# A change to a kernel

A Trainium2 kernel in raw Bass. Each change is traced through the code before it is run; then its result is given, and at the end why.

## The inputs

From the reference program:

~~~python
kernel_name = 'mk_decoder_postln_d1_seqx_r2_c735e5'
~~~

The reference program's inputs, by name, type and shape:

~~~text
x: float32 [16, 224, 512]
ctx_1024: float32 [16, 750, 512]
L0_attn_Wq: float32 [32, 32]
L0_attn_Wk: float32 [32, 32]
L0_attn_Wv: float32 [32, 32]
L0_attn_Wu: float32 [512, 512]
L0_attn_bu: float32 [512]
L0_xattn_Wq: float32 [512, 512]
L0_xattn_bq: float32 [512]
L0_xattn_Wk: float32 [512, 512]
L0_xattn_bk: float32 [512]
L0_xattn_Wv: float32 [512, 512]
L0_xattn_bv: float32 [512]
L0_ffn_wf: float32 [512, 512]
L0_ffn_uf: float32 [512, 512]
L0_ffn_bf: float32 [512]
L0_ffn_wi: float32 [512, 512]
L0_ffn_ui: float32 [512, 512]
L0_ffn_bi: float32 [512]
L0_ffn_wc: float32 [512, 512]
L0_ffn_uc: float32 [512, 512]
L0_ffn_bc: float32 [512]
L0_ffn_wo: float32 [512, 512]
L0_ffn_uo: float32 [512, 512]
L0_ffn_bo: float32 [512]
L0_ffn_in_c: float32 [512]
~~~

## The kernel

This version passes the check below. Parts that the changes do not touch are left out, as marked.

~~~python
from contextlib import ExitStack
import numpy as np
import concourse.bass as bass
from concourse import mybir
F32 = mybir.dt.float32
F32R = mybir.dt.float32r
BF16 = mybir.dt.bfloat16
ALU = mybir.AluOpType
ACT = mybir.ActivationFunctionType
AX = mybir.AxisListType
B, T, D = 16, 224, 512
H, C = 16, 32
TC = 2
R = T // TC
KC = D // 128
TX = 750
XC, XR = 6, 125
XH = TX // 2
G = 4
NG = H // G
NEG = -1.0e30
EPS = 1e-5
def wait(eng, sem, value):
    if not (isinstance(value, int) and value <= 0):
        eng.wait_ge(sem, value)
def within(n, end):
    return not isinstance(n, int) or 0 <= n < end
def load_weight(sp, buffer, landed, dram):
    sp.dma_start(buffer[:], dram.rearrange("(k p) e -> p k e", p=128)).then_inc(landed, 16)
def self_attention(nc, io, x1, raw, raw_in):
    with ExitStack() as ctx:
        def sb(name, shape, dt=F32):
            return ctx.enter_context(nc.sbuf_tensor("a_" + name, shape, dt))
        def sem(name):
# ... lines 35 to 57 stand in the diff
        p0 = sb("p0", [R, 2, G, R])
        p1 = sb("p1", [R, 2, G, T])
        pt0 = sb("pt0", [R, 2, G, T])
# ... lines 61 to 67 stand in the diff
        veps = sb("veps", [R, TC, 1])
# ... lines 69 to 78 stand in the diff
        diag_in = sem("diag_in")
        bu_in = sem("bu_in")
        prep_id = sem("prep_id")
# ... lines 82 to 102 stand in the diff
        wu_done = sem("wu_done")
        r_done = sem("r_done")
        stats_done = sem("stats_done")
        mv_done = sem("mv_done")
        veps_done = sem("veps_done")
        rstd_done = sem("rstd_done")
# ... lines 109 to 114 stand in the diff
            return (pt0[:, g % 2, :, R:T], pt1[:, g % 2, :, :], pt0[:, g % 2, :, 0:R])[unit]
# ... lines 116 to 233 stand in the diff
                if not within(b, B):
                    return
# ... lines 236 to 242 stand in the diff
                for i in range(first, last):
# ... lines 244 to 274 stand in the diff
                steps(b // 2, b % 2)
            with pe.Fori(2, B // 2 - 1) as i:
                for odd in range(2):
                    steps(i, odd)
            for b in range(B - 2, B + 1):
                steps(b // 2, b % 2)
            for part in range(3):
                wu(B - 1, (B - 1) % 2, 1, part)
# ... lines 283 to 343 stand in the diff
                for odd in range(2):
                    steps(2 * i + odd, odd)
            for b in range(B - 2, B + 1):
# ... lines 347 to 373 stand in the diff
                if not within(n, STEPS):
# ... lines 375 to 399 stand in the diff
                for c in range(TC):
                    wait(dve, r_done, TC * b + c + 1)
                    dve.bn_stats(stats[:, c, :], r[:, c, :]).then_inc(stats_done, 1)
                for c in range(TC):
                    dve.wait_ge(prep_act, 1)
# ... lines 405 to 407 left out
                dve.tensor_scalar(veps[:, :, 0], mv[:, :, 1], EPS, None, ALU.add).then_inc(veps_done, 1)
            def norm(b):
                if not within(b, B):
                    return
                wait(dve, rstd_done, b + 1)
                wait(dve, stored, 16 * b)
# ... lines 414 to 451 stand in the diff
                for odd in range(2):
# ... lines 453 to 488 stand in the diff
            def power(b):
                if not within(b, B):
                    return
                wait(pool, veps_done, b + 1)
# ... lines 493 to 508 stand in the diff
                steps(b)
            steps(B - 1)
            steps(B)
            power(B - 1)
def cross_attention(nc, io, x1, x2, raw, raw_in):
    with ExitStack() as ctx:
        def sb(name, shape, dt=F32):
            return ctx.enter_context(nc.sbuf_tensor("x_" + name, shape, dt))
        def sem(name):
            return ctx.enter_context(nc.semaphore("x_" + name))
        identity = sb("identity", [128, 128])
# ... lines 520 to 528 left out
        wq, wk, wv = raw
# ... lines 530 to 548 left out
        smax = sb("smax", [R, TC])
# ... lines 550 to 564 left out
        ps_s = ctx.enter_context(nc.psum_tensor("x_ps_s", [128, 4, 512], F32))
        ps_g = ctx.enter_context(nc.psum_tensor("x_ps_g", [128, 2, 512], F32))
        ps_h = ctx.enter_context(nc.psum_tensor("x_ps_h", [128, 2, 512], F32))
# ... lines 568 to 570 left out
        prep_mm = sem("prep_mm")
# ... lines 572 to 589 left out
        s_done = sem("s_done")
        dot_done = sem("dot_done")
        rowbias_done = sem("rowbias_done")
        max_done = sem("max_done")
        biased_done = sem("biased_done")
        shift_done = sem("shift_done")
        exp_done = sem("exp_done")
        rinv_done = sem("rinv_done")
        pt_done = sem("pt_done")
# ... lines 599 to 604 left out
        r_done = sem("r_done")
# ... lines 606 to 611 left out
        block = ctx.enter_context(nc.Block())
        def pair(bank, k):
            return bank[:, k // 2, (k % 2) * T:(k % 2) * T + T]
        @block.sync
        def _(sp):
            def loads(b):
                wait(sp, x1b_done, b)
                wait(sp, x1t_done, b)
                wait(sp, rowbias_done, b)
                sp.dma_start(x1_raw[:], x1[b].rearrange("(c p) d -> p c d", p=R)).then_inc(x1_in, 16)
                wait(sp, ctl_done, KC * b)
                sp.dma_start(ct_raw[:], io["ct"][b].rearrange("(k p) t -> p k t", p=128)).then_inc(ct_in, 16)
                if within(b - 3, B):
                    store(b - 3)
                wait(sp, cxl_done, XC * b)
                sp.dma_start(cx_raw[:], io["cx"][b].rearrange("(c p) d -> p c d", p=XR)).then_inc(cx_in, 16)
            def store(b):
                sp.wait_ge(xn_done, TC * (b + 1))
                sp.dma_start(x2[b].rearrange("(c p) d -> p c d", p=R), xn[:]).then_inc(stored, 16)
            sp.dma_start(bv_all[:], io["xbv"].rearrange("(a d) -> a d", a=1).to_broadcast((R, D))).then_inc(bias_in, 16)
            with nc.allow_non_contiguous_dma(reason="biases by partition"):
                sp.dma_start(bq[:], io["xbq"].rearrange("(k p a) -> p k a", p=128, a=1)).then_inc(bias_in, 16)
                sp.dma_start(bk[:], io["xbk"].rearrange("(k p a) -> p k a", p=128, a=1)).then_inc(bias_in, 16)
# ... lines 635 to 645 left out
        def _(pe):
            pe.wait_ge(raw_in[0], 16)
            pe.wait_ge(raw_in[1], 16)
            for dk in range(KC):
                for k in range(KC):
                    mm = pe.matmul(ps_s[:, dk, :], wq[:, k, 128 * dk:128 * dk + 128], wk[:, k, :], start=(k == 0), stop=(k == KC - 1))
                mm.then_inc(prep_mm, 1)
# ... lines 653 to 659 left out
            for k in range(KC):
                mm = pe.matmul(ps_h[0:R, 0, 0:1], bk_all[:, k, :], bq[:, k, :], start=(k == 0), stop=(k == KC - 1))
            mm.then_inc(prep_mm, 1)
# ... lines 663 to 665 left out
            def x1_turn(b):
                wait(pe, x1_in, 16 * (b + 1))
                wait(pe, otl_done, b - 1)
                for k in range(KC):
                    for c in range(TC):
                        mm = pe.transpose(ps_g[:, k // 2, (k % 2) * T + c * R:(k % 2) * T + c * R + R],
                                          x1_raw[:, c, 128 * k:128 * k + 128], identity[0:R, 0:R])
                mm.then_inc(x1t_done, 1)
            def p_turn(b):
                wait(pe, exp_done, TC * (b + 1))
                for j in range(XC):
                    for c in range(TC):
                        mm = pe.transpose(ps_s[0:XR, j // 2, (j % 2) * T + c * R:(j % 2) * T + c * R + R],
# ... lines 679 to 703 left out
            def s(b):
                wait(pe, ztl_done, b + 1)
                wait(pe, ctl_done, KC * (b + 1))
                wait(pe, ptl_done, b)
                for c in range(TC):
                    i = 0
                    for z, x in ((zt_hi, ct_hi), (zt_hi, ct_lo), (zt_lo, ct_hi)):
                        for k in range(KC):
                            for half in range(2):
                                mm = pe.matmul(ps_s[0:R, 2 * c + half, 0:XH + 1], z[:, k, c * R:c * R + R],
                                               x[:, k, half * XH:half * XH + XH + 1], start=(i == 0), stop=(i == 3 * KC - 1))
                            i += 1
                    mm.then_inc(s_done, 1)
# ... lines 717 to 727 left out
            def step(b):
                if within(b - 1, B):
                    p_turn(b - 1)
                if within(b, B):
                    zt(b)
                if within(b - 1, B):
                    ot(b - 1)
                if within(b, B):
                    s(b)
                if within(b + 1, B):
                    x1_turn(b + 1)
                if within(b - 1, B):
                    out(b - 1)
# ... lines 741 to 786 left out
            def exp(b):
                wait(act, pt_done, b)
                wait(act, rinv_done, b)
                for c in range(TC):
                    wait(act, shift_done, TC * b + c + 1)
                    act.activation(p[:, c, :].rearrange("p (a t) -> p a t", a=2), ps_s[0:R, 2 * c:2 * c + 2, 0:XH],
                                   ACT.Exp, bias=shift[:, c:c + 1], accum_out=rsum[:, c:c + 1]).then_inc(exp_done, 1)
            def step(b):
                if within(b - 1, B):
                    pth(b - 1)
                if within(b, B):
                    if not (isinstance(b, int) and b == 0):
                        cth(b)
                    zth(b)
                if within(b - 1, B):
                    oth(b - 1)
                if within(b, B):
                    cxh(b)
                    exp(b)
                if within(b + 1, B):
                    x1th(b + 1)
# ... lines 808 to 870 left out
            def residual(b, odd):
                wait(dve, x1b_done, b + 1)
                for c in range(TC):
                    wait(dve, out_done, TC * b + c + 1)
                    dve.scalar_tensor_tensor(out=r[:, c, :], in0=ps_h[0:R, c, :], scalar=rinv[:, c:c + 1], in1=x1b[:, odd, c, :],
                                             op0=ALU.mult, op1=ALU.add).then_inc(r_done, 1)
# ... lines 877 to 896 left out
            def step(b, odd):
                if within(b - 1, B):
                    ptl(b - 1)
                if within(b, B):
                    row_bias(b)
                if within(b - 2, B):
                    statistics(b - 2)
                if within(b, B):
                    ztl(b)
                if within(b - 2, B):
                    norm(b - 2)
                if within(b - 1, B):
                    otl(b - 1)
                if within(b, B):
                    row_max(b)
                if within(b + 1, B):
                    x1tl(b + 1)
                if within(b - 1, B):
                    residual(b - 1, 1 - odd)
                if within(b, B):
                    inverse(b)
# ... lines 918 to 953 left out
            def step(b, odd):
                if within(b, B):
                    residual_bias(b, odd)
                    ctl(b)
                if within(b - 2, B):
                    power(b - 2)
                if within(b, B):
                    cxl(b)
# ... lines 962 to 968 left out
def feed_forward(nc, io, x2, out, raw, raw_in):
    with ExitStack() as ctx:
        c_hi = ctx.enter_context(nc.sbuf_tensor("f_c_hi", [128, KC, T], F32R))
        c_lo = ctx.enter_context(nc.sbuf_tensor("f_c_lo", [128, KC, T], F32R))
        identity = ctx.enter_context(nc.sbuf_tensor("f_identity", [128, 128], F32))
        wo, uo = (tuple(ctx.enter_context(nc.sbuf_tensor(f"f_{n}_{part}", [128, KC, D], F32R)) for part in ("hi", "lo"))
# ... lines 975 to 977 left out
def recurrence(nc, io, x2, identity, c_hi, c_lo, wo, uo, raw, raw_in):
    GATES = ("f", "i", "c")
    HC = KC // 2
    with ExitStack() as ctx:
        def sb(name, shape, dt=F32):
            return ctx.enter_context(nc.sbuf_tensor("f_" + name, shape, dt))
        def sem(name):
            return ctx.enter_context(nc.semaphore("f_" + name))
# ... lines 986 to 999 left out
        ps_x = ctx.enter_context(nc.psum_tensor("f_ps_x", [128, 2, 512], F32))
# ... lines 1001 to 1095 left out
            def step(b, more=True):
                x_part(b)
                if more:
                    x_turn(b + 1)
                c_part(b)
# ... lines 1101 to 1126 left out
            def step(b, more=True):
                if more:
                    xth(b + 1)
                gates(b)
# ... lines 1131 to 1177 left out
            def step(b, more=True):
                if more:
                    xtl(b + 1)
                state(b)
# ... lines 1182 to 1192 left out
def output_gate(nc, io, x2, out, identity, c_hi, c_lo, wo, uo):
    SLOTS = 4
    with ExitStack() as ctx:
        def sb(name, shape, dt=F32):
            return ctx.enter_context(nc.sbuf_tensor("o_" + name, shape, dt))
        def sem(name):
            return ctx.enter_context(nc.semaphore("o_" + name))
        bo_all = sb("bo_all", [R, D])
        mhalf = sb("mhalf", [R, TC, 1])
        base = sb("base", [R, TC, D])
# ... lines 1203 to 1213 left out
        ps_x = ctx.enter_context(nc.psum_tensor("o_ps_x", [128, 2, 2, 512], F32))
        ps_o = ctx.enter_context(nc.psum_tensor("o_ps_o", [128, 2, 2, 512], F32))
# ... lines 1216 to 1226 left out
        r_done = sem("r_done")
# ... lines 1228 to 1240 left out
            def store(n, s):
                sp.wait_ge(y_done, n + 1)
                sp.dma_start(out[n].rearrange("(c p) d -> p c d", p=R), y[:, s, :, :]).then_inc(stored[s], 16)
# ... lines 1244 to 1254 left out
        def _(pe):
            for q in range(TC):
                i = 0
                for cp, up in ((c_hi, 0), (c_hi, 1), (c_lo, 0)):
                    for k in range(KC):
                        mm = pe.matmul(ps_o[0:R, 0, q, :], cp[:, k, q * R:q * R + R], uo[up][:, k, :],
                                       start=(i == 0), stop=(i == 3 * KC - 1))
                        i += 1
            mm.then_inc(base_mm, 1)
            def turn(i, u):
# ... lines 1265 to 1269 left out
                for k in range(KC):
                    for q in range(TC):
                        mm = pe.transpose(ps_x[:, s, k // 2, (k % 2) * T + q * R:(k % 2) * T + q * R + R],
                                          x2_raw[:, u % SLOTS, q, 128 * k:128 * k + 128], identity[0:R, 0:R])
                mm.then_inc(xt_done, 1)
            def product(i, u):
# ... lines 1276 to 1280 left out
                for q in range(TC):
                    j = 0
                    for xp, wp in ((xt_hi, 0), (xt_hi, 1), (xt_lo, 0)):
                        for k in range(KC):
                            mm = pe.matmul(ps_o[0:R, s, q, :], xp[:, s, k, q * R:q * R + R], wo[wp][:, k, :],
                                           start=(j == 0), stop=(j == 3 * KC - 1))
                            j += 1
                mm.then_inc(o_done, 1)
# ... lines 1289 to 1298 left out
        def _(act):
            def xth(n, u):
# ... lines 1301 to 1304 left out
                for k in range(2):
                    a = act.activation(xt_hi[:, u % 2, 2 * k:2 * k + 2, :], ps_x[:, u % 2, k, 0:2 * T], ACT.Copy)
                a.then_inc(xth_done, 1)
            def tanh(n, u):
# ... lines 1309 to 1311 left out
                wait(act, r_done, n - 1)
# ... lines 1313 to 1319 left out
            with act.Fori(1, B // SLOTS - 1) as i:
# ... lines 1321 to 1323 left out
        def _(dve):
            dve.wait_ge(base_mm, 1)
            dve.wait_ge(bo_in, 16)
            dve.tensor_tensor(base[:], ps_o[0:R, 0, :, :], bo_all[:, :].rearrange("p (a d) -> p a d", a=1).to_broadcast((R, TC, D)),
                              ALU.add).then_inc(base_done, 1)
            dve.wait_ge(base_done, 1)
            def xtl(n, u):
# ... lines 1331 to 1334 left out
                for k in range(2):
                    v = dve.tensor_tensor(xt_lo[:, s, 2 * k:2 * k + 2, :], ps_x[:, s, k, 0:2 * T], xt_hi[:, s, 2 * k:2 * k + 2, :],
                                          ALU.subtract)
                v.then_inc(xtl_done, 1)
            def with_base(n, u):
# ... lines 1340 to 1343 left out
                dve.tensor_tensor(pre[:, u % 2, :, :], ps_o[0:R, u % 2, :, :], base[:], ALU.add).then_inc(pre_done, 1)
            def statistics(n, u):
# ... lines 1346 to 1348 left out
                wait(dve, r_done, n + 1)
# ... lines 1350 to 1358 left out
                dve.tensor_scalar(veps[:, s, :, 0], mv[:, s, :, 1], EPS, None, ALU.add).then_inc(veps_done, 1)
            def norm(n, u):
# ... lines 1361 to 1365 left out
                for q in range(TC):
                    v = dve.tensor_scalar(y[:, s, q, :], r[:, s, q, :], mv[:, s, q, 0:1], rstd[:, s, q, :], ALU.subtract, ALU.mult)
# ... lines 1368 to 1377 left out
            with dve.Fori(1, B // SLOTS - 1) as i:
# ... lines 1379 to 1383 left out
        def _(pool):
            pool.memset(mhalf[:], -0.5).then_inc(made, 1)
            pool.wait_ge(made, 1)
            def residual(n, u):
                wait(pool, h_done, n + 1)
                wait(pool, y_done, n - 1)
                pool.tensor_tensor(r[:, u % 2, :, :], h[:, u % 2, :, :], x2_raw[:, u, :, :], ALU.add).then_inc(r_done, 1)
# ... lines 1391 to 1394 left out
            def steps(i):
                for u in range(SLOTS):
                    residual(SLOTS * i + u, u)
                    power(SLOTS * i + u, u)
            steps(0)
            with pool.Fori(1, B // SLOTS) as i:
                steps(i)
def decoder(nc, io, out):
    x1 = nc.dram_tensor("x1_scratch", (B, T, D), F32, kind="Internal").ap()
    x2 = nc.dram_tensor("x2_scratch", (B, T, D), F32, kind="Internal").ap()
    with ExitStack() as ctx:
        raw = [ctx.enter_context(nc.sbuf_tensor(f"w_raw{i}", [128, KC, D], F32)) for i in range(3)]
        raw_in = [ctx.enter_context(nc.semaphore(f"w_raw_in{i}")) for i in range(3)]
        self_attention(nc, io, x1, raw, raw_in)
        cross_attention(nc, io, x1, x2, raw, raw_in)
        feed_forward(nc, io, x2, out, raw, raw_in)
def kernel(**inputs):
    from concourse import bacc
    from concourse.bass_utils import run_bass_kernel_spmd
# ... lines 1414 to 1420 stand in the diff
        "wk": a["L0_attn_Wk"],
        "wv": a["L0_attn_Wv"],
        "wu_t": a["L0_attn_Wu"].T,
        "bu": a["L0_attn_bu"],
# ... lines 1425 to 1437 left out
    arrays, io = {}, {}
    for name, array in laid_out.items():
        arrays["in_" + name] = np.ascontiguousarray(array)
        io[name] = nc.dram_tensor("in_" + name, array.shape, F32, kind="ExternalInput").ap()
    out = nc.dram_tensor("out", (B, T, D), F32, kind="ExternalOutput").ap()
    decoder(nc, io, out)
    result = run_bass_kernel_spmd(nc, [arrays], core_ids=[0])
    return result.results[0]["out"]
~~~

## The check

Each version is built for the chip and then run in the instruction-level simulator with its race detector on. The run must end, and the outputs must be finite and agree with the reference within bounds. A version can fail by a data race, a semaphore race, a deadlock, NaN or inf, wrong values, a read of memory that it has not written, or a refusal by the build. The simulator fills memory that was never written with NaN and refuses most reads of bytes that still belong to an earlier tile. The race detector takes semaphore waits and drains, with what follows from them, as order. Queue order serves between TensorE's matmuls and transposes, except in the row-tile case below; on another engine it does not order a compute instruction's write after an earlier compute instruction's read, whatever the distance. It also counts as data races, when nothing orders them, two engines on one PSUM bank and 32-partition quadrant, reads included; two matmuls from different row tiles of one tiling mode into one bank and quadrant; and two Pool instructions in which different Q7 cores both read or both write the same 16 partitions, the cores being counted from each operand's start partition. A wait on an engine's compute instruction covers its earlier compute instructions. Most reads of SBUF or PSUM bytes last written under another tensor's name are refused, padding included.

## Change 1, to the kernel above

~~~diff
--- before.py
+++ after.py
@@ -35,23 +35,21 @@
             return ctx.enter_context(nc.semaphore("a_" + name))
         identity = sb("identity", [128, 128])
         identity_b = sb("identity_b", [R, R], BF16)
-        mask = sb("mask", [R, G, R], BF16)
-        wq3 = sb("wq3", [C, 3, C])
-        wk3 = sb("wk3", [C, 3, C])
-        a_f = sb("a_f", [3 * C, 3 * C])
-        a_stack = sb("a_stack", [3 * C, 3 * C], F32R)
+        mask = sb("mask", [R, 2, R], BF16)
+        wq4 = sb("wq4", [C, G, C])
+        wk4 = sb("wk4", [C, G, C])
+        a_diag = sb("a_diag", [128, 128])
         wv_diag = sb("wv_diag", [128, 128])
         wu_raw = sb("wu_raw", [128, KC, D])
         w_hi = sb("w_hi", [128, KC, D], F32R)
         w_lo = sb("w_lo", [128, KC, D], F32R)
-        identity_r = sb("identity_r", [R, R], F32R)
-        bu_all = sb("bu_all", [R, D])
-        bu_hi = sb("bu_hi", [R, D], F32R)
-        bu_lo = sb("bu_lo", [R, D], F32R)
-        xs_raw = sb("xs_raw", [3 * C, NG, G, T])
-        xs = sb("xs", [3 * C, NG, G, T], F32R)
-        v_raw = sb("v_raw", [R, 2, NG, TC, 128])
-        zs = sb("zs", [3 * C, 2, G, T], F32R)
+        bu_raw = sb("bu_raw", [128, D])
+        bu_split = sb("bu_split", [128, D], F32R)
+        two_rows = sb("two_rows", [128, R])
+        two_rows_r = sb("two_rows_r", [128, R], F32R)
+        xt = sb("xt", [128, 2, NG, T])
+        xrow = sb("xrow", [R, 2, TC, D])
+        zs = sb("zs", [128, NG, T])
         nmax = sb("nmax", [R, 2, TC, G])
         rsum = sb("rsum", [R, 2, TC, G])
         rinv = sb("rinv", [R, 2, TC, G])
@@ -61,7 +59,6 @@
         pt1 = sb("pt1", [R, 2, G, R])
         yt_hi = sb("yt_hi", [128, 2, NG, T], F32R)
         yt_lo = sb("yt_lo", [128, 2, NG, T], F32R)
-        xres = sb("xres", [R, TC, D])
         r = sb("r", [R, TC, D])
         stats = sb("stats", [R, TC, 6])
         mv = sb("mv", [R, TC, 2])
@@ -69,10 +66,10 @@
         mhalf = sb("mhalf", [R, TC, 1])
         rstd = sb("rstd", [R, TC, 1])
         xn = sb("xn", [R, TC, D])
-        ps_s = ctx.enter_context(nc.psum_tensor("a_ps_s", [128, 3, 512], F32))
+        ps_s = ctx.enter_context(nc.psum_tensor("a_ps_s", [128, G, 512], F32))
         ps_t = ctx.enter_context(nc.psum_tensor("a_ps_t", [128, 2, 512], F32))
         ps_w = ctx.enter_context(nc.psum_tensor("a_ps_w", [128, 512], F32))
-        ps_y = ctx.enter_context(nc.psum_tensor("a_ps_y", [128, 2, 512], F32))
+        ps_z = ctx.enter_context(nc.psum_tensor("a_ps_z", [128, 512], F32))
         const_ready = sem("const_ready")
         w_in = sem("w_in")
         wu_in = sem("wu_in")
@@ -82,21 +79,17 @@
         prep_mm = sem("prep_mm")
         prep_act = sem("prep_act")
         prep_dve = sem("prep_dve")
-        xs_in = [sem(f"xs_in{i}") for i in range(NG)]
-        v_in = [sem(f"v_in{i}") for i in range(2 * NG)]
-        res_in = sem("res_in")
-        xh_done = sem("xh_done")
-        xl_done = sem("xl_done")
+        xt_in = [sem(f"xt_in{i}") for i in range(2)]
+        xrow_in = [sem(f"xrow_in{i}") for i in range(2)]
         z_done = sem("z_done")
-        zh_done = sem("zh_done")
-        zl_done = sem("zl_done")
+        zc_done = sem("zc_done")
         s_done = sem("s_done")
         max_done = sem("max_done")
         exp_done = sem("exp_done")
         rinv_done = sem("rinv_done")
         norm_done = sem("norm_done")
         t_done = sem("t_done")
-        pt_done = [sem(f"pt_done{i}") for i in range(3)]
+        pt_done = sem("pt_done")
         pv_done = sem("pv_done")
         yh_done = sem("yh_done")
         yl_done = sem("yl_done")
@@ -109,6 +102,7 @@
         xn_done = sem("xn_done")
         stored = sem("stored")
         STEPS = B * NG
+        PAIRS = STEPS // 2
         def unit_bank(unit):
             return ps_t[0:R, int(unit > 0), 0:G * R].rearrange("p (h t) -> p h t", h=G)
         def transposed(g, unit):
@@ -116,118 +110,97 @@
         block = ctx.enter_context(nc.Block())
         @block.sync
         def _(sp):
-            for j in range(3):
-                sp.dma_start(wq3[:, j, :], io["wq"]).then_inc(w_in, 16)
-                sp.dma_start(wk3[:, j, :], io["wk"]).then_inc(w_in, 16)
-            def loads(b, odd, g):
-                n = NG * b + g
-                if g == 3 and within(b - 2, B):
-                    wait(sp, r_done, TC * (b - 2))
-                wait(sp, xl_done, n - 3)
-                for j in range(3):
-                    sp.dma_start(xs_raw[C * j:C * j + C, g, :, :],
-                                 io["xt"][b, :, G * g:G * g + G, :]).then_inc(xs_in[g], 16)
-                if g == 3 and within(b - 2, B):
-                    residual_input(b - 2)
-                if g == 0 and within(b - 4, B):
-                    store(b - 4)
-                if g >= 2:
-                    values(b, odd, g - 2)
-                elif within(b - 1, B):
-                    values(b - 1, 1 - odd, g + 2)
-            def values(b, odd, g):
-                wait(sp, pv_done, NG * b + g - 2 * NG + 1)
-                sp.dma_start(v_raw[:, odd, g, :, :], io["x"][b, :, 128 * g:128 * g + 128]
-                             .rearrange("(c p) d -> p c d", p=R)).then_inc(v_in[NG * odd + g], 16)
-            def residual_input(b):
-                sp.dma_start(xres[:], io["x"][b].rearrange("(c p) d -> p c d", p=R)).then_inc(res_in, 16)
+            def columns(b, odd):
+                if not within(b, B):
+                    return
+                wait(sp, s_done, 2 * NG * (b - 1))
+                sp.dma_start(xt[:, odd, :, :], io["xt"][b].rearrange("(g p) t -> p g t", p=128)).then_inc(xt_in[odd], 16)
+            def rows(b, odd):
+                if not within(b, B):
+                    return
+                wait(sp, r_done, TC * (b - 1))
+                sp.dma_start(xrow[:, odd, :, :], io["x"][b].rearrange("(c p) d -> p c d", p=R)).then_inc(xrow_in[odd], 16)
             def store(b):
+                if not within(b, B):
+                    return
                 sp.wait_ge(xn_done, TC * (b + 1))
                 sp.dma_start(x1[b].rearrange("(c p) d -> p c d", p=R), xn[:]).then_inc(stored, 16)
-            for g in range(2):
-                loads(0, 0, g)
+            def step(b, odd):
+                columns(b + 1, 1 - odd)
+                rows(b, odd)
+                store(b - 2)
+            for j in range(G):
+                sp.dma_start(wq4[:, j, :], io["wq"]).then_inc(w_in, 16)
+                sp.dma_start(wk4[:, j, :], io["wk"]).then_inc(w_in, 16)
+            columns(0, 0)
             load_weight(sp, wu_raw, wu_in, io["wu_t"])
             sp.wait_ge(const_ready, 1)
             for g in range(G):
                 sp.dma_start(wv_diag[C * g:C * g + C, C * g:C * g + C], io["wv"]).then_inc(diag_in, 16)
-            sp.dma_start(bu_all[:], io["bu"].rearrange("(a d) -> a d", a=1).to_broadcast((R, D))).then_inc(bu_in, 16)
-            for n in range(2, 4 * NG):
-                loads(n // NG, n // NG % 2, n % NG)
+            sp.wait_ge(const_ready, 2)
+            for row in (0, 32):
+                sp.dma_start(bu_raw[row:row + 1, :], io["bu"].rearrange("(a d) -> a d", a=1)).then_inc(bu_in, 16)
+            for b in range(2):
+                step(b, b)
             for i, name in enumerate(("xwq", "xwk", "xwv_t")):
                 load_weight(sp, raw[i], raw_in[i], io[name])
-            with sp.Fori(2, B // 2) as i:
+            with sp.Fori(1, B // 2 - 1) as i:
                 for odd in range(2):
-                    for g in range(NG):
-                        loads(2 * i + odd, odd, g)
-            values(B - 1, 1, 2)
-            values(B - 1, 1, 3)
-            store(B - 4)
-            for b in (B - 2, B - 1):
-                sp.wait_ge(r_done, TC * b)
-                residual_input(b)
-                store(b - 1)
-            store(B - 1)
+                    step(2 * i + odd, odd)
+            for b in range(B - 2, B + 2):
+                step(b, b % 2)
             sp.wait_ge(stored, 16 * B)
         @block.tensor
         def _(pe):
-            pe.wait_ge(const_ready, 5)
-            pe.wait_ge(w_in, 6 * 16)
-            pe.matmul(ps_y[0:3 * C, 0, 0:3 * C], wq3[:, :, :], wk3[:, :, :], start=True, stop=True).then_inc(prep_mm, 1)
-            def z(n, g, half):
+            pe.wait_ge(const_ready, 8)
+            pe.wait_ge(w_in, 2 * G * 16)
+            pe.matmul(ps_z[:, 0:128], wq4[:, :, :], wk4[:, :, :], start=True, stop=True).then_inc(prep_mm, 1)
+            def z(m, odd, j, landed):
+                if not within(m, PAIRS):
+                    return
+                wait(pe, xt_in[odd], 16 * landed)
+                wait(pe, yl_done, 2 * m - 4)
+                wait(pe, zc_done, m)
+                pe.matmul(ps_z[:, 0:2 * T], a_diag[:], xt[:, odd, 2 * j:2 * j + 2, :], start=True, stop=True).then_inc(z_done, 1)
+            def s(n, m, odd, g, half):
                 if not within(n, STEPS):
                     return
                 if half == 0:
-                    wait(pe, xl_done, n + 1)
-                wait(pe, zl_done, 2 * (n - 1) + half + 1)
-                bank = 1 - half
-                if bank == 0:
-                    wait(pe, yl_done, n - 4)
-                pe.matmul(ps_y[0:3 * C, bank, 0:2 * T], a_stack[:], xs[:, g, 2 * half:2 * half + 2, :],
-                          start=True, stop=True).then_inc(z_done, 1)
-            def s(n, g, banks):
-                if not within(n, STEPS):
-                    return
-                if 0 in banks:
-                    wait(pe, zl_done, 2 * (n + 1))
-                for bank in banks:
-                    wait(pe, exp_done, 3 * (n - 1) + bank + 1)
-                    if bank < 2:
-                        for h in range(2):
-                            pe.matmul(ps_s[0:R, bank, h * T:h * T + T], zs[:, g % 2, 2 * bank + h, R:T],
-                                      xs[:, g, 2 * bank + h, :], start=(h == 0), stop=False, skip_group_check=True)
-                        diagonal = ps_s[0:R, bank, 0:2 * T].rearrange("p (h t) -> p h t", h=2)[:, :, R:T]
-                        pe.matmul(diagonal, identity_b[:], mask[:, 0:2, :], start=False, stop=True,
-                                  skip_group_check=True).then_inc(s_done, 1)
-                    else:
-                        for h in range(G):
-                            pe.matmul(ps_s[0:R, 2, h * R:h * R + R], zs[:, g % 2, h, 0:R], xs[:, g, h, 0:R],
-                                      start=(h == 0), stop=False, skip_group_check=True)
-                        pe.matmul(ps_s[0:R, 2, 0:G * R], identity_b[:], mask[:, :, :], start=False, stop=True,
-                                  skip_group_check=True).then_inc(s_done, 1)
+                    wait(pe, zc_done, m + 1)
+                wait(pe, exp_done, 2 * (n - 1) + half + 1)
+                heads = (2 * half, 2 * half + 1)
+                for h in heads:
+                    rows = slice(C * h, C * h + C)
+                    pe.matmul(ps_s[0:R, h, 0:T], zs[rows, g, R:T], xt[rows, odd, g, :], start=True, stop=False, skip_group_check=True)
+                for h in heads:
+                    rows = slice(C * h, C * h + C)
+                    pe.matmul(ps_s[0:R, h, T:T + R], zs[rows, g, 0:R], xt[rows, odd, g, 0:R], start=False, stop=False,
+                              skip_group_check=True)
+                for h in heads:
+                    mm = pe.matmul(ps_s[0:R, h, R:T + R], identity_b[:], mask[:, :, :], start=False, stop=True, skip_group_check=True)
+                mm.then_inc(s_done, 1)
             def t(n, g, units):
                 if not within(n, STEPS):
                     return
                 for unit in units:
                     wait(pe, norm_done, 2 * n + (2 if unit == 2 else 1))
-                    wait(pe, pt_done[(0, 2, 1)[unit]], n + (1 if unit == 2 else 0))
+                    wait(pe, pt_done, (3 * n - 2, 3 * n, 3 * n + 2)[unit])
                     for h in range(G):
                         src = (p1[:, g % 2, h, 0:R], p1[:, g % 2, h, R:T], p0[:, g % 2, h, :])[unit]
                         mm = pe.transpose(ps_t[0:R, int(unit > 0), h * R:h * R + R], src, identity[0:R, 0:R])
                     mm.then_inc(t_done, 1)
-            def pv(n, g, odd, landed):
+            def pv(n, g, odd, landed, m):
                 if not within(n, STEPS):
                     return
-                for unit in range(3):
-                    wait(pe, pt_done[unit], n + 1)
-                wait(pe, v_in[NG * odd + g], 16 * landed)
-                last_z = min(n + 4, STEPS - 1) if isinstance(n, int) else n + 4
-                wait(pe, zl_done, 2 * last_z + 2)
+                wait(pe, pt_done, 3 * (n + 1))
+                wait(pe, xrow_in[odd], 16 * landed)
+                wait(pe, zc_done, min(m, PAIRS) if isinstance(m, int) else m)
                 wait(pe, yl_done, n)
                 for h in range(G):
-                    pe.matmul(ps_y[C * h:C * h + C, 0, 0:T], v_raw[:, odd, g, 0, C * h:C * h + C], pt0[:, g % 2, h, :],
+                    pe.matmul(ps_z[C * h:C * h + C, 0:T], xrow[:, odd, 0, 128 * g + C * h:128 * g + C * h + C], pt0[:, g % 2, h, :],
                               start=True, stop=False, skip_group_check=True)
                 for h in range(G):
-                    mm = pe.matmul(ps_y[C * h:C * h + C, 0, R:T], v_raw[:, odd, g, 1, C * h:C * h + C], pt1[:, g % 2, h, :],
+                    mm = pe.matmul(ps_z[C * h:C * h + C, R:T], xrow[:, odd, 1, 128 * g + C * h:128 * g + C * h + C], pt1[:, g % 2, h, :],
                                    start=False, stop=True, skip_group_check=True)
                 mm.then_inc(pv_done, 1)
             def wu(b, odd, c, part):
@@ -236,7 +209,7 @@
                 if part == 0:
                     wait(pe, yl_done, NG * (b + 1))
                     wait(pe, r_done, TC * b + c)
-                products = [(identity_r[:], bu_hi[:]), (identity_r[:], bu_lo[:])]
+                products = [(two_rows_r[:], bu_split[:])]
                 for y, w in ((yt_hi, w_hi), (yt_hi, w_lo), (yt_lo, w_hi)):
                     products += [(y[:, odd, k, c * R:c * R + R], w[:, k, :]) for k in range(KC)]
                 first, last = PARTS[part]
@@ -244,31 +217,31 @@
                     mm = pe.matmul(ps_w[0:R, :], *products[i], start=(i == 0), stop=(i == len(products) - 1))
                 if last == len(products):
                     mm.then_inc(wu_done, 1)
-            PARTS = ((0, 3), (3, 8), (8, 2 + 3 * KC))
-            pe.wait_ge(prep_dve, 1)
-            for n in range(2):
-                for half in range(2):
-                    z(n, n, half)
+            PARTS = ((0, 3), (3, 8), (8, 1 + 3 * KC))
+            pe.wait_ge(prep_act, 1)
+            z(0, 0, 0, 1)
             pe.wait_ge(wu_in, 16)
             pe.wait_ge(diag_in, 4 * 16)
             for k in range(KC):
                 if k >= 2:
-                    pe.wait_ge(prep_dve, k)
+                    pe.wait_ge(prep_dve, k - 1)
                 pe.matmul(ps_s[:, k % 2, :], wv_diag[:], wu_raw[:, k, :], start=True, stop=True).then_inc(prep_mm, 1)
-            pe.wait_ge(prep_dve, 2 + KC)
+            pe.wait_ge(prep_dve, KC + 1)
             def steps(i, odd):
                 b = 2 * i + odd
                 for g in range(NG):
                     n = NG * b + g
                     projection = {3: (b - 1, 1 - odd, 0), 0: (b - 2, odd, 1)}.get(g, (-1, 0, 0))
-                    s(n, g, (0, 1))
+                    s(n, 2 * b + g // 2, odd, g, 0)
                     wu(*projection, 0)
-                    s(n, g, (2,))
-                    pv(n - 3, (g - 3) % NG, *((odd, i + 1) if g == 3 else (1 - odd, i + odd)))
+                    s(n, 2 * b + g // 2, odd, g, 1)
+                    pv(n - 3, (g - 3) % NG, *((odd, i + 1) if g == 3 else (1 - odd, i + odd)), 2 * b + (1, 2, 2, 3)[g])
                     t(n - 2, (g - 2) % NG, (2,))
                     wu(*projection, 1)
-                    for half in range(2):
-                        z(n + 2, (g + 2) % NG, half)
+                    if g == 0:
+                        z(2 * b + 1, odd, 1, i + 1)
+                    if g == 2:
+                        z(2 * b + 2, 1 - odd, 0, i + odd + 1)
                     wu(*projection, 2)
                     t(n - 1, (g - 1) % NG, (0, 1))
             for b in range(4):
@@ -283,61 +256,53 @@
         @block.scalar
         def _(act):
             act.wait_ge(prep_mm, 1)
-            act.activation(a_f[:], ps_y[0:3 * C, 0, 0:3 * C], ACT.Copy, scale=float(D) ** -0.5).then_inc(prep_act, 1)
-            act.wait_ge(prep_act, 1)
-            act.activation(a_stack[:], a_f[:], ACT.Copy).then_inc(prep_act, 1)
-            def exp(n, g, banks):
+            act.wait_ge(const_ready, 8)
+            for g in range(G):
+                own = slice(C * g, C * g + C)
+                a = act.activation(a_diag[own, own], ps_z[own, C * g:C * g + C], ACT.Copy, scale=float(D) ** -0.5)
+            a.then_inc(prep_act, 1)
+            def exp(n, g, half):
                 if not within(n, STEPS):
                     return
-                for bank in banks:
-                    wait(act, t_done, 3 * (n - 2) + (3 if bank == 2 else 2))
-                    wait(act, max_done, 3 * n + bank + 1)
-                    c = 0 if bank == 2 else 1
-                    for h in range(G) if bank == 2 else (2 * bank, 2 * bank + 1):
-                        src = ps_s[0:R, 2, h * R:h * R + R] if c == 0 else ps_s[0:R, bank, (h % 2) * T:(h % 2) * T + T]
+                wait(act, t_done, 3 * (n - 1))
+                wait(act, max_done, 2 * n + half + 1)
+                for h in (2 * half, 2 * half + 1):
+                    for c in (1, 0):
+                        src = ps_s[0:R, h, 0:T] if c else ps_s[0:R, h, T:T + R]
                         e = act.activation((p1 if c else p0)[:, g % 2, h, :], src, ACT.Exp, bias=nmax[:, g % 2, c, h:h + 1],
                                            accum_out=rsum[:, g % 2, c, h:h + 1])
-                    e.then_inc(exp_done, 1)
-            def pt_copy(n, g):
-                if not within(n, STEPS):
-                    return
-                wait(act, pv_done, n - 1)
-                wait(act, t_done, 3 * n + 2)
-                act.activation(transposed(g, 1), unit_bank(1), ACT.Copy).then_inc(pt_done[1], 1)
+                e.then_inc(exp_done, 1)
             def yh(n, g, b, odd):
                 if not within(n, STEPS):
                     return
                 if g == 0:
                     wait(act, wu_done, TC * (b - 1))
                 wait(act, pv_done, n + 1)
-                act.activation(yt_hi[:, odd, g, :], ps_y[:, 0, 0:T], ACT.Copy).then_inc(yh_done, 1)
-            def zh(n, g, half):
-                if not within(n, STEPS):
-                    return
-                wait(act, s_done, 3 * (n - 1))
-                wait(act, z_done, 2 * n + half + 1)
-                act.activation(zs[:, g % 2, 2 * half:2 * half + 2, :], ps_y[0:3 * C, 1 - half, 0:2 * T], ACT.Copy).then_inc(zh_done, 1)
-            for n in range(2):
-                for half in range(2):
-                    zh(n, n, half)
+                act.activation(yt_hi[:, odd, g, :], ps_z[:, 0:T], ACT.Copy).then_inc(yh_done, 1)
+            def z_copy(m, j):
+                if not within(m, PAIRS):
+                    return
+                wait(act, z_done, m + 1)
+                wait(act, s_done, 4 * (m - 1))
+                act.activation(zs[:, 2 * j:2 * j + 2, :], ps_z[:, 0:2 * T], ACT.Copy).then_inc(zc_done, 1)
+            z_copy(0, 0)
             for k in range(KC):
                 act.wait_ge(prep_mm, 2 + k)
                 act.activation(w_hi[:, k, :], ps_s[:, k % 2, :], ACT.Copy).then_inc(prep_act, 1)
-            act.wait_ge(const_ready, 5)
-            act.activation(identity_r[:], identity[0:R, 0:R], ACT.Copy).then_inc(prep_act, 1)
-            act.wait_ge(bu_in, 16)
-            act.activation(bu_hi[:], bu_all[:], ACT.Copy).then_inc(prep_act, 1)
+            act.activation(two_rows_r[:], two_rows[:], ACT.Copy).then_inc(prep_act, 1)
+            act.wait_ge(bu_in, 32)
+            act.activation(bu_split[:], bu_raw[:], ACT.Copy).then_inc(prep_act, 1)
             def steps(b, odd):
                 for g in range(NG):
                     n = NG * b + g
                     y_odd = odd if g == 3 else 1 - odd
-                    pt_copy(n - 2, (g - 2) % NG)
-                    exp(n, g, (0,))
+                    exp(n, g, 0)
                     yh(n - 3, (g - 3) % NG, b, y_odd)
-                    exp(n, g, (1,))
-                    for half in range(2):
-                        zh(n + 2, (g + 2) % NG, half)
-                    exp(n, g, (2,))
+                    exp(n, g, 1)
+                    if g == 0:
+                        z_copy(2 * b + 1, 1)
+                    if g == 2:
+                        z_copy(2 * b + 2, 0)
             for b in range(4):
                 steps(b, b % 2)
             with act.Fori(2, B // 2 - 1) as i:
@@ -347,27 +312,17 @@
                 steps(b, b % 2)
         @block.vector
         def _(dve):
-            def xh(n, g, b):
+            def smax(n, g, half):
                 if not within(n, STEPS):
                     return
-                wait(dve, xs_in[g], 48 * (b + 1))
-                wait(dve, s_done, 3 * (n - 3))
-                dve.tensor_copy(xs[:, g, :, :], xs_raw[:, g, :, :]).then_inc(xh_done, 1)
-            def smax(n, g, banks):
-                if not within(n, STEPS):
-                    return
-                for bank in banks:
-                    wait(dve, s_done, 3 * n + bank + 1)
-                    if bank == 2:
-                        dve.tensor_reduce(nmax[:, g % 2, 0, :], ps_s[0:R, 2, 0:G * R].rearrange("p (h t) -> p h t", h=G),
-                                          AX.X, ALU.max, negate=True).then_inc(max_done, 1)
-                        continue
-                    dve.tensor_reduce(nmax[:, g % 2, 1, 2 * bank:2 * bank + 2], ps_s[0:R, bank, 0:2 * T].rearrange("p (h t) -> p h t", h=2),
-                                      AX.X, ALU.max, negate=True).then_inc(max_done, 1)
+                wait(dve, s_done, 2 * n + half + 1)
+                heads = slice(2 * half, 2 * half + 2)
+                dve.tensor_reduce(nmax[:, g % 2, 1, heads], ps_s[0:R, heads, 0:T], AX.X, ALU.max, negate=True)
+                dve.tensor_reduce(nmax[:, g % 2, 0, heads], ps_s[0:R, heads, T:T + R], AX.X, ALU.max, negate=True).then_inc(max_done, 1)
             def inverse(n, g):
                 if not within(n, STEPS):
                     return
-                wait(dve, exp_done, 3 * (n + 1))
+                wait(dve, exp_done, 2 * (n + 1))
                 wait(dve, norm_done, 2 * (n - 1))
                 dve.reciprocal(rinv[:, g % 2, :, :], rsum[:, g % 2, :, :]).then_inc(rinv_done, 1)
             def pt_copy(n, g, unit):
@@ -375,25 +330,18 @@
                     return
                 wait(dve, pv_done, n - 1)
                 wait(dve, t_done, 3 * n + unit + 1)
-                dve.tensor_copy(transposed(g, unit), unit_bank(unit)).then_inc(pt_done[unit], 1)
+                dve.tensor_copy(transposed(g, unit), unit_bank(unit)).then_inc(pt_done, 1)
             def yl(n, g, odd):
                 if not within(n, STEPS):
                     return
                 wait(dve, yh_done, n + 1)
-                dve.tensor_tensor(yt_lo[:, odd, g, :], ps_y[:, 0, 0:T], yt_hi[:, odd, g, :], ALU.subtract).then_inc(yl_done, 1)
-            def zl(n, g, half):
-                if not within(n, STEPS):
-                    return
-                wait(dve, zh_done, 2 * n + half + 1)
-                low = zs[2 * C:3 * C, g % 2, 2 * half:2 * half + 2, :]
-                dve.tensor_tensor(low, ps_y[2 * C:3 * C, 1 - half, 0:2 * T], low, ALU.subtract).then_inc(zl_done, 1)
-            def residual(b, c):
+                dve.tensor_tensor(yt_lo[:, odd, g, :], ps_z[:, 0:T], yt_hi[:, odd, g, :], ALU.subtract).then_inc(yl_done, 1)
+            def residual(b, odd, c):
                 if not within(b, B):
                     return
-                wait(dve, res_in, 16 * (b + 1))
                 wait(dve, wu_done, TC * b + c + 1)
                 wait(dve, xn_done, TC * b)
-                dve.tensor_tensor(r[:, c, :], ps_w[0:R, :], xres[:, c, :], ALU.add).then_inc(r_done, 1)
+                dve.tensor_tensor(r[:, c, :], ps_w[0:R, :], xrow[:, odd, c, :], ALU.add).then_inc(r_done, 1)
             def statistics(b):
                 if not within(b, B):
                     return
@@ -414,38 +362,29 @@
                 for c in range(TC):
                     dve.tensor_scalar(xn[:, c, :], r[:, c, :], mv[:, c, 0:1], rstd[:, c, :], ALU.subtract, ALU.mult)\
                        .then_inc(xn_done, 1)
-            xh(0, 0, 0)
-            xh(1, 1, 0)
-            xh(2, 2, 0)
-            dve.wait_ge(prep_act, 2)
-            dve.tensor_tensor(a_stack[2 * C:3 * C, :], a_f[2 * C:3 * C, :], a_stack[2 * C:3 * C, :], ALU.subtract).then_inc(prep_dve, 1)
-            for n in range(2):
-                for half in range(2):
-                    zl(n, n, half)
             for k in range(KC):
-                dve.wait_ge(prep_act, 3 + k)
+                dve.wait_ge(prep_act, 2 + k)
                 dve.tensor_tensor(w_lo[:, k, :], ps_s[:, k % 2, :], w_hi[:, k, :], ALU.subtract).then_inc(prep_dve, 1)
-            dve.wait_ge(prep_act, 4 + KC)
-            dve.tensor_tensor(bu_lo[:], bu_all[:], bu_hi[:], ALU.subtract).then_inc(prep_dve, 1)
+            dve.wait_ge(prep_act, 3 + KC)
+            low = slice(32, 33)
+            dve.tensor_tensor(bu_split[low, :], bu_raw[low, :], bu_split[low, :], ALU.subtract).then_inc(prep_dve, 1)
             def steps(b, odd):
                 for g in range(NG):
                     n = NG * b + g
                     y_odd = odd if g == 3 else 1 - odd
                     if g < TC:
-                        residual(b - 2, g)
-                    smax(n, g, (0, 1))
+                        residual(b - 2, odd, g)
+                    smax(n, g, 0)
                     inverse(n - 1, (g - 1) % NG)
-                    pt_copy(n - 2, (g - 2) % NG, 0)
-                    smax(n, g, (2,))
-                    xh(n + 3, (g + 3) % NG, b + (g + 3) // NG)
+                    for unit in range(2):
+                        pt_copy(n - 2, (g - 2) % NG, unit)
+                    smax(n, g, 1)
                     yl(n - 3, (g - 3) % NG, y_odd)
                     pt_copy(n - 2, (g - 2) % NG, 2)
                     if g == 1:
                         statistics(b - 2)
                     if g == 2:
                         norm(b - 2)
-                    for half in range(2):
-                        zl(n + 2, (g + 2) % NG, half)
             for b in range(4):
                 steps(b, b % 2)
             with dve.Fori(2, B // 2 - 1) as i:
@@ -453,36 +392,35 @@
                     steps(2 * i + odd, odd)
             for b in range(B - 2, B + 1):
                 steps(b, b % 2)
-            residual(B - 1, 0)
-            residual(B - 1, 1)
+            residual(B - 1, 1, 0)
+            residual(B - 1, 1, 1)
             statistics(B - 1)
             norm(B - 1)
         @block.gpsimd
         def _(pool):
             pool.memset(wv_diag[:], 0.0).then_inc(const_ready, 1)
+            pool.memset(bu_raw[:], 0.0).then_inc(const_ready, 1)
+            pool.memset(a_diag[:], 0.0).then_inc(const_ready, 1)
+            pool.memset(two_rows[:], 0.0).then_inc(const_ready, 1)
             pool.memset(identity[:], 1.0).then_inc(const_ready, 1)
             pool.memset(mask[:], 0.0).then_inc(const_ready, 1)
             pool.memset(mhalf[:], -0.5).then_inc(const_ready, 1)
-            pool.wait_ge(const_ready, 4)
+            pool.wait_ge(const_ready, 7)
             pool.affine_select(out=identity[:], in_=identity[:], compare_op=ALU.is_equal, fill=0.0, base=0,
                                pattern=[[-1, 128]], channel_multiplier=1).then_inc(prep_id, 1)
             pool.affine_select(out=mask[:], in_=mask[:], compare_op=ALU.is_ge, fill=NEG, base=0,
-                               pattern=[[0, G], [-1, R]], channel_multiplier=1).then_inc(prep_id, 1)
+                               pattern=[[0, 2], [-1, R]], channel_multiplier=1).then_inc(prep_id, 1)
             pool.wait_ge(prep_id, 2)
+            pool.memset(two_rows[0:1, :], 1.0).then_inc(prep_id, 1)
+            pool.wait_ge(prep_id, 3)
+            pool.memset(two_rows[32:33, :], 1.0).then_inc(prep_id, 1)
+            pool.wait_ge(prep_id, 4)
             pool.tensor_copy(identity_b[:], identity[0:R, 0:R]).then_inc(const_ready, 1)
-            pool.wait_ge(const_ready, 5)
-            def xl(n, g):
-                if not within(n, STEPS):
-                    return
-                wait(pool, xh_done, n + 1)
-                wait(pool, norm_done, 2 * (n - 3))
-                low = xs[C:2 * C, g, :, :]
-                pool.tensor_tensor(low, xs_raw[C:2 * C, g, :, :], low, ALU.subtract).then_inc(xl_done, 1)
+            pool.wait_ge(const_ready, 8)
             def normalise(n, g):
                 if not within(n, STEPS):
                     return
                 wait(pool, rinv_done, n + 1)
-                wait(pool, xl_done, min(n + 4, STEPS) if isinstance(n, int) else n + 4)
                 for c, p, w in ((1, p1, T), (0, p0, R)):
                     inv = rinv[:, g % 2, c, :].rearrange("p (h a) -> p h a", a=1).to_broadcast((R, G, w))
                     pool.tensor_tensor(p[:, g % 2, :, :], p[:, g % 2, :, :], inv, ALU.mult).then_inc(norm_done, 1)
@@ -493,16 +431,12 @@
                 wait(pool, xn_done, TC * b)
                 pool.tensor_tensor(rstd[:], veps[:], mhalf[:], ALU.pow).then_inc(rstd_done, 1)
                 wait(pool, rstd_done, b + 1)
-            xl(0, 0)
-            xl(1, 1)
-            xl(2, 2)
             def steps(b):
                 for g in range(NG):
                     n = NG * b + g
                     normalise(n - 1, (g - 1) % NG)
                     if g == 2:
                         power(b - 2)
-                    xl(n + 3, (g + 3) % NG)
             for b in range(3):
                 steps(b)
             with pool.Fori(3, B - 1) as b:
@@ -1414,7 +1348,7 @@
     a = {k: np.asarray(v) for k, v in inputs.items()}
     laid_out = {
         "x": a["x"],
-        "xt": a["x"].reshape(B, T, H, C).transpose(0, 3, 2, 1),
+        "xt": a["x"].transpose(0, 2, 1),
         "cx": a["ctx_1024"],
         "ct": a["ctx_1024"].transpose(0, 2, 1),
         "wq": a["L0_attn_Wq"],
~~~

### Trace

1. The hunks in order.
   - Allocations: the 96-row split buffers go. `a_diag`, `xt[128,2,NG,T]`, `xrow`, a single `zs[128,NG,T]`, `bu_raw`/`bu_split` and `two_rows` come in.
   - PSUM: `ps_s` grows from 3 to 4 banks, and `ps_y` (2) becomes `ps_z` (1).
   - Semaphores: `xt_in`, `xrow_in`, `zc_done`, and one `pt_done`.
   - SP: `columns`, `rows`, `store`.
   - PE: `z` per pair of steps, `s` per half on 32-row slices, and new waits in `t`, `pv`, `wu`.
   - ACT: `a_diag` blocks, `exp` per half, `z_copy`.
   - DVE: `smax`, all three `pt_copy` units, `residual` from `xrow`.
   - Pool: more memsets, no `xl`.
   - Host: `xt` becomes `transpose(0, 2, 1)`.

2. Space. PSUM is 4+2+1+1 = 8 banks, exactly full. SBUF shrinks: about 43 KB per partition goes with `xs_raw`, `xs` and `v_raw` alone, and the new buffers need less.

3. Setup counts. Pool makes seven memsets, then `identity_b`, so `const_ready` reaches 8. PE and ACT wait for 8. SP's `wait_ge(const_ready, 2)` covers the first two memsets, `wv_diag` and `bu_raw`. The memset of `two_rows[32:33]` counts its cores from partition 32, unlike the full memset; `wait_ge(const_ready, 7)` and `wait_ge(prep_id, 3)` stand before it. `prep_act` goes 1 (`a_diag`), 2..5 (`w_hi`), 6 (`two_rows_r`), 7 (`bu_split`). DVE waits 2+k and 3+KC = 7, which agrees. `prep_dve` ends at 5 = KC+1, and the bank reuse wait k-1 means `w_lo` of k-2.

4. Bias. Row 0 of `bu_split` holds the rounded bias and row 32 becomes the remainder. Every other row is zero from the memset. `two_rows` has ones in rows 0 and 32, so one product adds high and low. The products number 1+12 = 13, matching PARTS. Both DVE inputs start at partition 32.

5. Are the diagonal blocks right? `wq4` and `wk4` repeat the matrix four times, so each 32x32 diagonal block of `ps_z` is the wanted product. ACT copies those onto a zeroed `a_diag` after `const_ready` 8. In `xt`, row 128g+32h+c is head 4g+h, the same order as `xrow[..., 128 * g + C * h]`.

6. Does the bank accumulation in `s` give the right sums? For head h, the first matmul with `start=True` clears the bank's bits and writes columns 0:224. The second writes 224:336 with `start=False` where bits are clear, so it overwrites; the Trainium skill's PSUM page states that rule. The mask covers 112:336, 224 columns from `[R,2,R]`: columns 112:224 are the diagonal of the late queries, 224:336 that of the early ones. Each `start=True` is in its own head's bank, so no other group is cleared.

7. Do row tiles collide? Head h uses rows 32h and bank h, so two 32-row tiles never write one bank. The mask matmul (112 rows) shares that bank but runs in the full-row mode, not as another row tile of the same mode. The Trainium skill's TensorE page says MATMULs start and complete in program order, and it lists start partition 96 as a legal tile position. `s_done` sits on the last mask and covers both heads.

8. `ps_z` is shared by `z` and `pv`. PE order is z(0); at g=0, pv(4b-3) then z(2b+1); at g=2, pv(4b-1) then z(2b+2). The wait `2 * m - 4` gives 4b-2 and 4b, exactly the yl of those pv. For pv, the last z issued needs zc 2b+1, 2b+2, 2b+2, 2b+3, matching `2 * b + (1, 2, 2, 3)[g]`. At b=15, g=3 the value 33 is clipped to PAIRS = 32. ACT's `yh` and DVE's `yl` are chained by `yh_done`, so the two readers do not meet in the bank.

9. `zs` reuse. z_copy(m) overwrites pair m-2, whose last step is 2m-3; two increments per step give 4(m-1), as written. z_copy(2b+2) at g=2 needs 8b+4, the s of 4b+1, already issued. s at g=2 needs zc 2b+2 from ACT's g=0 turn.

10. `xt` and `xrow` DMAs. columns(b) waits 8(b-1), every s through b-2, so the parity buffer is free. Landed counts: z(2b+1) uses i+1; z(2b+2) uses i+1 for even b and i+2 for odd b. rows(b) waits r_done 2(b-1), residual b-2; that follows wu and so every pv of the batch. `residual` lost its `res_in` wait: the chain is wu_done, then yl_done, then pv behind `xrow_in`, so the load is still ordered. pv(4b) takes i+1; the earlier three use i+odd, right for batch b-1. A further load on the same semaphore cannot start until those waits are past.

11. `pt_done` on one engine. DVE order is units 0, 1, 2, so counts are 3n+1..3n+3. t unit 0 waits 3n-2 (unit 0 of n-1); unit 1 waits 3n (unit 2 of n-1, same bank); unit 2 waits 3n+2 (unit 1 of n). pt writes wait pv n-2. All agree.

12. `exp` and reductions. exp(n) waits t_done 3(n-1), all of t(n-2), so p and rsum of that parity are read. s(n, half) waits exp of the same half at n-1, and that exp waited `max_done`. nmax rewriting follows s(n), which follows exp(n-1). ACT on banks 0,1 and DVE on banks 2,3 are disjoint.

13. Is there a cycle? Middle step n: exp(n,0) needs t(n-2,2); that needs pt_copy(n-2,1), which DVE runs after smax(n,0) and inverse(n-1) and before yl(n-3). yl needs yh, after exp(n,0). z at g=0 needs yl(n-3), and t(n-1,1) needs pt_copy(n-2,2), after yl. Nothing returns to an earlier wait. wu at g=0 needs residual(b-2,0), DVE's first act of the step.

14. Pool's removed `xl` waits protected only buffers now gone; normalise still waits `rinv_done`, which follows `exp_done`. Ends: SP runs b to 17, storing batch 15; PE's b=16 issues pv 61..63 and wu(15,0), then wu(15,1) waits r_done 31, met by DVE's trailing residual(15,1,0). The statistics lines partly left out are unchanged.

15. No fault is found. The riskiest new access is the 32-row `s` matmuls sharing banks with the full-row mask; `ps_s[0:R, h, ...]`, one bank per head, keeps the 32-row tiles apart. The next is `ps_z` shared by z and pv, closed by the `yl_done` and `zc_done` waits. The forecast is a pass, the residual risk being the builder's or detector's view of the row tiles.

Verdict before the run: it passes the check (chance of passing: 80 in 100).

### Result

The version passed the check. It also gave the right result on a Trainium2 chip.

## Why change 1 passed

A near version failed with a data race:

~~~text
RaceCondition: Serialization hazard (Pool instruction with Q7 core 2 writing SBUF partitions 32-47 then Pool instruction with Q7 core 0 writing SBUF partitions 32-47): the earlier instruction is Pool instruction #14 and engine Pool is only synchronized with Pool instructions through #11 when the current instruction issues; two Q7 cores both reading, or both writing, the same 16 SBUF partitions at the same time can corrupt data and hang the Pool engine (seen on trn2 hardware). Make the Pool engine wait for the earlier instruction's completion before it issues the current one.
Earlier instruction:
[cut]
~~~

From that version to this one:

~~~diff
--- before.py
+++ after.py
@@ -411,5 +411,7 @@
             pool.affine_select(out=mask[:], in_=mask[:], compare_op=ALU.is_ge, fill=NEG, base=0,
                                pattern=[[0, 2], [-1, R]], channel_multiplier=1).then_inc(prep_id, 1)
+            pool.wait_ge(prep_id, 2)
             pool.memset(two_rows[0:1, :], 1.0).then_inc(prep_id, 1)
+            pool.wait_ge(prep_id, 3)
             pool.memset(two_rows[32:33, :], 1.0).then_inc(prep_id, 1)
             pool.wait_ge(prep_id, 4)
~~~

The easiest place to break is Pool's setup. Two `affine_select` calls write `identity` (128 partitions) and `mask` (112), both from partition 0, so core 2 writes 32-47. `pool.memset(two_rows[32:33, :], 1.0)` starts at partition 32, and the message counts core 0 there as the writer of 32-47. Different tensors do not help: by the check and the message, the rule concerns the 16 partitions, not the bytes.

Here `pool.wait_ge(prep_id, 2)` holds until both selects have finished, and `pool.wait_ge(prep_id, 3)` then holds the row-32 memset behind the row-0 one. The full memsets are covered by `pool.wait_ge(const_ready, 7)`, and the later `identity_b` copy by `pool.wait_ge(prep_id, 4)`.

The near version lacks exactly the waits for 2 and 3. Its message reports core 2, then core 0, on 32-47, with the earlier instruction beyond the last synchronised one. The pair is likely an `affine_select` and the row-32 memset; the message as shown names neither. Whether one of the two waits alone would suffice is not run. The Trainium skill's GPSIMD page supports the ground: consecutive Pool instructions are not a barrier between Q7 cores. The run on the chip also gave the right result.

The trace in hindsight. Step 3 decided it: it named the row-32 memset's core count and the waits for `const_ready` 7 and `prep_id` 3, but not the wait for `prep_id` 2, and it gave the full memset as the partner, not the `affine_select` calls. Step 15 ranked other accesses as riskiest.

False: step 1, "new waits in `t`, `pv`, `wu`": `wu` changes its products, not its waits. Step 2, "about 43 KB": `xs_raw`, `xs` and `v_raw` are 14336 + 14336 + 8192 = 36864 bytes. Step 14, `xl` waits "protected only buffers now gone": they also kept `xl`, starting at partition 32, apart from `normalise`, starting at 0; with `xl` removed, none is needed.

The pass settles the doubt over row tiles sharing banks with the mask matmul.

To carry over. When a change adds a Pool instruction whose operand starts away from partition 0, check that a completion wait or an explicit drain separates it from every other Pool instruction that, like it, reads or, like it, writes the same 16 partitions through another core, even in another tensor.
